# A change to a kernel

A Trainium2 kernel in raw Bass. Each change is traced through the code before it is run; then its result is given, and at the end why.

## The inputs

From the reference program:

~~~python
kernel_name = 'mk_audio_tower_d1_tok_audfeat512_r4_3da636'
_drawn_inputs = setup_inputs
def setup_inputs(seed: int=0):
    np.random.seed(seed)
    _w = jnp.asarray
    def _rec_inputs():
        import jax
        import jax.numpy as jnp
        _rk = jax.random.key(seed)
        x = -0.000392918 + 0.999932 * jax.random.normal(jax.random.fold_in(_rk, 1), (64, 125, 128), jnp.float32)
        return x
    x = _rec_inputs()
    def _L0_tok_setup():
        import jax, jax.numpy as jnp
        import numpy as np
        from jax import lax
        B, T, D = (32, 256, 128)
        UNITS, WINDOW = (128, 3)
        key = jax.random.key(seed)
        k1, k2 = jax.random.split(key)
        x = jax.random.normal(k1, (B, T, D), dtype=jnp.float32)
        kernel = jax.random.normal(k2, (WINDOW, D, UNITS * 3), dtype=jnp.float32) * 0.05
        return {'x': x, 'kernel': kernel}
    _L0_tok_all = _L0_tok_setup()
    _L0_tok_in = {k: v for k, v in _L0_tok_all.items() if k in ('kernel',)}
    del _L0_tok_all
    def _L0_attn_setup():
        import jax, jax.numpy as jnp
        import numpy as np
        BATCH, SEQ, CH, ORDER = (4, 2048, 128, 64)
        def _rtf_kernel(A, B, L):
            C = A.shape[0]
            a = jnp.concatenate([jnp.ones((C, 1), A.dtype), A], axis=-1)
            a_f = jnp.fft.rfft(a, n=L, axis=-1)
            b_f = jnp.fft.rfft(B, n=L, axis=-1)
            return jnp.fft.irfft(b_f / a_f, n=L, axis=-1)
        key = jax.random.key(seed)
        k1, k2, k3 = jax.random.split(key, 3)
        x = jax.random.normal(k1, (BATCH, SEQ, CH), dtype=jnp.float32)
        A = 0.01 * jax.random.normal(k2, (CH, ORDER), dtype=jnp.float32)
        B = 0.01 * jax.random.normal(k3, (CH, ORDER), dtype=jnp.float32)
        h0 = jnp.zeros((1,), dtype=jnp.float32)
        return {'x': x, 'A': A, 'B': B, 'h0': h0}
    _L0_attn_all = _L0_attn_setup()
    _L0_attn_in = {k: v for k, v in _L0_attn_all.items() if k in ('A', 'B', 'h0')}
    del _L0_attn_all
    def _L0_ffn_setup():
        import jax, jax.numpy as jnp
        import numpy as np
        TOP_K = 2
        key = jax.random.key(seed)
        k1, k2, k3, k4 = jax.random.split(key, 4)
        B, S, D, F, E = (4, 128, 128, 512, 16)
        hidden_states = jax.random.normal(k1, (B, S, D), dtype=jnp.float32)
        gate_weight = jax.random.normal(k2, (E, D), dtype=jnp.float32) * 0.02
        w1 = jax.random.normal(k3, (E, F, D), dtype=jnp.float32) * 0.02
        w2 = jax.random.normal(k4, (E, D, F), dtype=jnp.float32) * 0.02
        return {'hidden_states': hidden_states, 'gate_weight': gate_weight, 'w1': w1, 'w2': w2}
    _L0_ffn_all = _L0_ffn_setup()
    _L0_ffn_in = {k: v for k, v in _L0_ffn_all.items() if k in ('gate_weight', 'w1', 'w2')}
    del _L0_ffn_all
    return {'x': x, 'L0_tok_kernel': _L0_tok_in['kernel'], 'L0_attn_A': _L0_attn_in['A'], 'L0_attn_B': _L0_attn_in['B'], 'L0_attn_h0': _L0_attn_in['h0'], 'L0_ffn_gate_weight': _L0_ffn_in['gate_weight'], 'L0_ffn_w1': _L0_ffn_in['w1'], 'L0_ffn_w2': _L0_ffn_in['w2']}
def setup_inputs(seed=0):
    import zlib
    import numpy as np
    out = dict(_drawn_inputs(seed))
    spreads = {}
    factors = {'L0_attn_A': 5.213}
    for name, (base, spread) in spreads.items():
        noise = np.random.default_rng([zlib.crc32(name.encode()), seed]).standard_normal(out[name].shape)
        drawn = base * np.exp(spread * noise) if base else spread * noise
        out[name] = jnp.asarray(drawn.astype(out[name].dtype))
    for name, factor in factors.items():
        out[name] = (out[name] * factor).astype(out[name].dtype)
    return out
~~~

## The kernel

This version passes the check below. Parts that the changes do not touch are left out, as marked.

~~~python
from contextlib import ExitStack
import numpy as np
import concourse.bass as bass
from concourse import mybir
FP32 = mybir.dt.float32
FP32R = mybir.dt.float32r
BF16 = mybir.dt.bfloat16
I32 = mybir.dt.int32
ALU = mybir.AluOpType
ACT = mybir.ActivationFunctionType
AX = mybir.AxisListType
B, TIN, D = 64, 125, 128
WIN = 3
T = TIN - WIN + 1
ORDER = 64
NF = T // 2 + 1
E, FF = 16, 512
EPS = 1e-5
CB = 4
NCH = B // CB
CW = CB * T
XW = CB * TIN
NV = XW - WIN + 1
# ... lines 24 to 41 stand in the diff
NEG = -3.0e38
ARENA = 10128
def tables():
# ... lines 45 to 57 left out
def build(nc, x, wconv, fa, fb, h0, gate, w1, w2, dft, idft, code, rank, out, kpad, table):
    ctx = ExitStack()
    def sb(name, shape, dt=FP32):
        return ctx.enter_context(nc.sbuf_tensor(name, shape, dt))
    def pb(name):
        return ctx.enter_context(nc.psum_tensor(name, [128, 512], FP32))
    def sem(name):
# ... lines 65 to 75 stand in the diff
        wl = sb("wl", [128, WIN, 3 * D], FP32R)
        xh = sb("xh", [128, 2, XW], FP32R)
        xl = sb("xl", [128, 2, XW], FP32R)
        arena = sb("arena", [128, ARENA])
# ... lines 80 to 94 left out
        xin = carve(XBUF, CB, D)
# ... lines 96 to 104 left out
        x2T = carve(2, 4, T)
        L = carve(B, E)
# ... lines 107 to 115 left out
        small = carve(7, E)
        y = carve(2, E)
        at = E * FF
# ... lines 119 to 121 left out
        maskb = BIG[:, at:at + B * E // 2].bitcast(BF16)
        at += B * E // 2
        ohl = BIG[:, at:at + OBUF * 64].bitcast(BF16).rearrange("p (k n) -> p k n", k=OBUF)
        at += OBUF * 64
        ohh = BIG[:, at:at + OBUF * (NT // 2)].bitcast(BF16).rearrange("p (k n) -> p k n", k=OBUF)
        ohq = BIG[:, at + OBUF * (NT // 2):at + OBUF * (NT // 2) + 128].bitcast(BF16).rearrange("p (k n) -> p k n", k=2)
        S = OHS.rearrange("p a b e -> p (a b e)").rearrange("p (k f) -> p k f", k=4)
        RT = x2T.rearrange("p a b t -> p (a b) t")
        gl0 = gl[:, 0].rearrange("p c b -> p (c b)")
        gl1 = gl[:, 1].rearrange("p c b -> p (c b)")
        mx = gl0[:, 0:4 * B].rearrange("p (n b) -> p n b", n=4)
        pos = gl0[:, 4 * B:6 * B]
        wgt = gl1[:, 0:3 * B].rearrange("p (n b) -> p n b", n=3)
        idx = gl1[:, 3 * B:3 * B + NT].bitcast(I32)
# ... lines 136 to 144 stand in the diff
        ve1 = sb("ve1", [128, 2, CB])
        rs1 = sb("rs1", [128, 2, CB])
        mhalf = sb("mhalf", [128, HB])
        ident = sb("ident", [128, 128])
# ... lines 149 to 151 left out
        ab = XN[:, B - 1].rearrange("p (a n) -> p a n", a=2)
        gate_in = XN[0:E, B - 4]
        kp = H[:, B - 2:B].rearrange("p a n -> p (a n)")
        abT = XN[0:ORDER, B - 3:B - 1]
# ... lines 156 to 162 stand in the diff
        nmr = sb("nmr", [128, 2, HB])
        trib = sb("trib", [128, 128], BF16)
        oneb = sb("oneb", [128, 128], BF16)
        smi = sb("smi", [128, 2, E], I32)
        iotb = sb("iotb", [128, NT], BF16)
        rep = sb("rep", [E, 128])
        bmask = sb("bmask", [128, HB])
        onef = sb("onef", [128, 128])
        P = [pb(f"P{n}") for n in range(8)]
        PG, PX, PH, PR, PW = P[0:3], P[3], P[4], P[5:7], P[7]
        const_in = sem("const_in")
        wk_in = sem("wk_in")
        ab_in = sem("ab_in")
        x_in = [sem(f"x_in{n}") for n in range(XBUF)]
# ... lines 177 to 183 stand in the diff
        pool_const = sem("pool_const")
        pool_step = sem("pool_step")
# ... lines 186 to 189 left out
        wsplit = sem("wsplit")
# ... lines 191 to 206 left out
        conv_mm = sem("conv_mm")
# ... lines 208 to 218 left out
        route_step = sem("route_step")
        mask_ready = sem("mask_ready")
        prefix_mm = sem("prefix_mm")
# ... lines 222 to 226 left out
        onehot_pool = sem("onehot_pool")
        act_square = sem("act_square")
# ... lines 229 to 234 stand in the diff
        g_transposed = sem("g_transposed")
        GT_ready = sem("GT_ready")
        expert_mm = sem("expert_mm")
        silu_done = sem("silu_done")
# ... lines 239 to 241 left out
        R_ready = sem("R_ready")
        tail_mm = sem("tail_mm")
# ... lines 244 to 269 stand in the diff
                sp.dma_start(w1in[:, n], w1r[n]).then_inc(w1_in[n], 16)
            for c in range(2, NCH):
                sp.wait_ge(w1_transposed, c - 1)
                sp.dma_start(w1in[:, c % 2], w1r[c]).then_inc(w1_in[c % 2], 16)
# ... lines 274 to 281 stand in the diff
                sp.wait_ge(xn2_act, g + 1)
                for lo, hi in ((0, SPLIT), (SPLIT, T)):
                    sp.dma_start(tv[lo:hi, g * HB:(g + 1) * HB], XN[lo:hi, g * HB:(g + 1) * HB]).then_inc(table_out, 16)
            sp.wait_ge(table_out, 2 * NHB * 16)
            sp.wait_ge(x2_transposed, 2 * NHB)
            sp.dma_start(w2_sb, w2.rearrange("e d f -> d e f")).then_inc(w2_in, 16)
            sp.wait_ge(esum_clear, NHB)
            sp.dma_start(table[0:1, :], esum[0:1, 0:D]).then_inc(zero_out, 16)
            ov = out.rearrange("b t d -> t b d")
            for g in range(NHB):
                sp.wait_ge(mixed, 2 * (g + 1))
                for lo, hi in ((0, SPLIT), (SPLIT, T)):
                    sp.dma_start(ov[lo:hi, g * HB:(g + 1) * HB], H[lo:hi, g * HB:(g + 1) * HB]).then_inc(out_done, 16)
            sp.wait_ge(out_done, 2 * NHB * 16)
        @block.gpsimd
        def _(pool):
# ... lines 298 to 303 stand in the diff
                               pattern=[[-1, 128]], channel_multiplier=1).then_inc(ident_ok, 1)
            pool.affine_select(out=trib[:], in_=onef[:], compare_op=ALU.is_gt, fill=0.0, base=0,
                               pattern=[[1, 128]], channel_multiplier=-1)
            pool.affine_select(out=rep[:].rearrange("p (b e) -> p b e", b=HB),
                               in_=onef[0:E, :].rearrange("p (b e) -> p b e", b=HB),
                               compare_op=ALU.is_equal, fill=0.0, base=0,
                               pattern=[[0, HB], [-1, E]], channel_multiplier=1)
            pool.affine_select(out=bmask[:], in_=onef[:, 0:HB], compare_op=ALU.is_ge, fill=0.0, base=0,
                               pattern=[[-E, HB]], channel_multiplier=1).then_inc(pool_step, 1)
            pool.wait_ge(pool_step, 1)
            pool.affine_select(out=bmask[:], in_=bmask[:], compare_op=ALU.is_gt, fill=0.0, base=E,
                               pattern=[[E, HB]], channel_multiplier=-1)
            pool.iota(iotb[:], pattern=[[1, NT]], base=0, channel_multiplier=0,
                      allow_small_or_imprecise_dtypes=True).then_inc(pool_const, 1)
            def reverse(c, k):
                pool.wait_ge(cell_step, 3 * c + 3)
                cv, ov, dst = (a[:, k].rearrange("p (b t) -> p b t", b=CB) for a in (cc, og, hR))
                nc.gpsimd.tensor_tensor(dst[:, :, ::-1], cv, ov, ALU.mult).then_inc(hR_ready, 1)
# ... lines 322 to 334 left out
            for g in range(NHB):
# ... lines 336 to 340 left out
                pool.memset(esum[:, g * E * FF // NHB:(g + 1) * E * FF // NHB], 0.0).then_inc(esum_clear, 1)
# ... lines 342 to 349 left out
            pool.wait_ge(table_out, 2 * NHB * 16)
# ... lines 351 to 359 left out
        def _(pe):
            def x_transposes(c, k, nth):
                pe.wait_ge(x_in[k], 16 * (nth + 1))
                if not (isinstance(c, int) and c == 0):
                    pe.wait_ge(xl_ready, c)
                for q in range(CB):
                    mm = nc.tensor.transpose(PX[:, q * TIN:(q + 1) * TIN], xin[0:TIN, k, q], ident[0:TIN, 0:TIN])
                mm.then_inc(x_transposed, 1)
            def gates(c, k, first):
                pe.wait_ge(xl_ready, c + 1)
                for g in range(3):
                    if not first:
                        pe.wait_ge(gate_act, 3 * c - 3 + g + 1)
                    at, left = slice(g * D, (g + 1) * D), 3 * WIN
                    for w in range(WIN):
                        for wpart, xpart in ((wh, xh), (wh, xl), (wl, xh)):
                            left -= 1
                            mm = nc.tensor.matmul(PG[g][:, 0:NV], wpart[:, w, at], xpart[:, k, w:w + NV],
                                                  start=(left == 3 * WIN - 1), stop=(left == 0))
                    mm.then_inc(gate_mm, 1)
            def h_transposes(c, k, first, second):
# ... lines 381 to 388 left out
                for q in range(CB):
                    mm = nc.tensor.transpose(PR[k][0:T, q * D:(q + 1) * D], hR[:, k, q * T:(q + 1) * T], ident[:])
                mm.then_inc(h_transposed, 1)
            def w1_transposes(e, k, nth, first):
# ... lines 393 to 395 left out
                for q in range(4):
                    mm = nc.tensor.transpose(PW[:, q * 128:(q + 1) * 128], w1in[:, k, q], ident[:])
                mm.then_inc(w1_transposed, 1)
            def logits(n):
# ... lines 400 to 419 stand in the diff
                                      abT[:, which], start=True, stop=True)
            mm.then_inc(filt_mm, 1)
            x_transposes(2, 2, 0)
            gates(1, 1, False)
            pe.wait_ge(filt_step, FILT_LAST - 1)
            nc.tensor.matmul(PW[:, 0:T], fr[:, 10], idft_sb[:, 0:T], start=True, stop=False)
            nc.tensor.matmul(PW[:, 0:T], fr[:, 11], idft_sb[:, T:2 * T], start=False, stop=True).then_inc(filt_mm, 1)
# ... lines 427 to 429 left out
            for c in range(2, 4):
                x_transposes(c + 1, (c + 1) % XBUF, (c + 1) // XBUF)
                gates(c, c % 2, False)
                h_transposes(c - 1, (c - 1) % 2, False, c == 2)
                w1_transposes(c - 1, (c - 1) % 2, (c - 1) // 2, False)
            with pe.Fori(1, NCH // 4 - 1) as i:
                for k in range(4):
                    c = i * 4 + k
                    x_transposes(c + 1, (k + 1) % XBUF, i + (k + 1) // XBUF)
                    gates(c, k % 2, False)
                    h_transposes(c - 1, (k + 1) % 2, False, False)
                    w1_transposes(c - 1, (k + 1) % 2, i * 2 + (k + 1) // 2 - 1, False)
            for c in range(NCH - 4, NCH):
                if c + 1 < NCH:
                    x_transposes(c + 1, (c + 1) % XBUF, (c + 1) // XBUF)
                gates(c, c % 2, False)
                h_transposes(c - 1, (c - 1) % 2, False, False)
                w1_transposes(c - 1, (c - 1) % 2, (c - 1) // 2, False)
            h_transposes(NCH - 1, (NCH - 1) % 2, False, False)
# ... lines 449 to 462 stand in the diff
                pe.wait_ge(xn2_act, n // 2 + 1)
                if n >= 2:
                    pe.wait_ge(x2T_ready, n - 1)
                for q in range(4):
                    mm = nc.tensor.transpose(PR[n % 2][:, q * T:(q + 1) * T], XN[0:T, 4 * n + q], ident[0:T, 0:T])
                mm.then_inc(x2_transposed, 1)
                if n >= 1:
                    logits(n - 1)
# ... lines 471 to 481 stand in the diff
                    pe.wait_ge(onehot_act, share(n, ON_ACT) + 1)
                if n % OBUF in ON_POOL:
# ... lines 484 to 496 stand in the diff
                    pe.wait_ge(GT_ready, n - 1)
                nc.tensor.transpose(P[4 + k % 2][:, 0:SLOT], G[:, k], ident[:]).then_inc(g_transposed, 1)
            regs = [pe.alloc_register(f"pe_expert{k}") for k in range(UNROLL)]
            def experts_of(n):
                pe.load(regs, eid[0:1, bass.ds(n, UNROLL)])
            def expert(n, k, reg, first):
                e = pe.snap(regs[reg], min_val=0, max_val=E - 1)
                pe.wait_ge(GT_ready, n + 1)
                if not first:
# ... lines 506 to 518 stand in the diff
                    g_transpose(i * UNROLL + (k + 1), (k + 1) % GBUF, i * (UNROLL // GBUF) + (k + 1) // GBUF)
                    expert(i * UNROLL + k, k, k, False)
                g_transpose(i * UNROLL + UNROLL, 0, i * (UNROLL // GBUF) + UNROLL // GBUF)
                expert(i * UNROLL + (UNROLL - 1), UNROLL - 1, UNROLL - 1, False)
            rest = NT // UNROLL * UNROLL
            pe.load(regs[0:NT - rest], eid[0:1, rest:NT])
            for n in range(rest, NT):
                if n + 1 < NT:
                    g_transpose(n + 1, (n + 1) % GBUF, (n + 1) // GBUF)
                expert(n, n % UNROLL, n - rest, False)
            pe.wait_ge(esum_step, NT)
            for e in range(E):
                if e >= 4:
                    pe.wait_ge(y_step, e - 3)
                nc.tensor.matmul(P[e % 4][:, :], onef[:], esum[:, e * FF:(e + 1) * FF],
                                 start=True, stop=True).then_inc(hsum_mm, 1)
            pe.wait_ge(y_step, E + 1)
            nc.tensor.transpose(P[4][0:E, 0:128], y[:, 1, :], ident[:]).then_inc(tail_mm, 1)
# ... lines 537 to 542 stand in the diff
                    pe.wait_ge(mixed, n - 3)
                nc.tensor.matmul(P[n % 4][0:T, :], RT[:, n // 2, 0:T], yv[:, (n % 2) * 512:(n % 2 + 1) * 512],
                                 start=True, stop=True).then_inc(mix_mm, 1)
        @block.scalar
        def _(act):
            def gate_acts(c, k, first):
                for g, (dst, func) in enumerate(((zg, ACT.Tanh), (fg, ACT.Sigmoid), (og, ACT.Sigmoid))):
                    act.wait_ge(gate_mm, 3 * c + g + 1)
                    if not first and g == 0:
                        act.wait_ge(h_ready, c - 1)
                        act.wait_ge(hR_ready, c - 1)
                    src = PG[g][:, 0:XW].rearrange("p (b t) -> p b t", b=CB)[:, :, 0:T]
                    nc.scalar.activation(dst[:, k].rearrange("p (b t) -> p b t", b=CB), src, func).then_inc(gate_act, 1)
            def copy_xT(c, k, first):
                act.wait_ge(x_transposed, c + 1)
                if not first:
                    act.wait_ge(gate_mm, 3 * c - 3)
                nc.scalar.copy(xh[:, k], PX[:, 0:XW]).then_inc(xh_ready, 1)
            def copy_H(c):
                act.wait_ge(h_transposed, c + 1)
                nc.scalar.copy(H[0:T, bass.ds(c * CB, CB)].rearrange("p b c -> p (b c)") if not isinstance(c, int)
                               else H[0:T, c * CB:(c + 1) * CB].rearrange("p b c -> p (b c)"),
                               PH[0:T, :]).then_inc(H_ready, 1)
            def copy_w1T(e):
                act.wait_ge(w1_transposed, e + 1)
# ... lines 568 to 578 stand in the diff
            copy_w1T(0)
            act.wait_ge(filt_step, FILT_LAST)
            act.dma_start(kpad, kp[:]).then_inc(kpad_out, 16)
            for c in range(2, 4):
                copy_xT(c + 1, (c + 1) % 2, False)
# ... lines 584 to 593 stand in the diff
                    copy_xT(c + 1, (k + 1) % 2, False)
                    gate_acts(c, k % 2, False)
                    copy_H(c - 1)
                    copy_w1T(c - 1)
            for c in range(NCH - 4, NCH):
                if c + 1 < NCH:
                    copy_xT(c + 1, (c + 1) % 2, False)
                gate_acts(c, c % 2, False)
# ... lines 602 to 605 left out
            for g in range(NCG):
                act.wait_ge(conv_mm, g + 1)
# ... lines 608 to 611 left out
            for n in range(2 * NHB):
# ... lines 613 to 622 left out
                nc.scalar.copy(x2T[:, n % 2].rearrange("p b t -> p (b t)"), PR[n % 2][:, 0:4 * T]).then_inc(x2T_ready, 1)
            for h in range(2):
                act.wait_ge(logits_mm, (h + 1) * NHB)
                nc.scalar.copy(L[0:T, h * 32:(h + 1) * 32].rearrange("p b e -> p (b e)"), P[h][0:T, :]).then_inc(L_ready, 1)
# ... lines 627 to 630 left out
            for n in range(2 * B):
                if n % OBUF in ON_ACT:
                    m = share(n, ON_ACT)
                    if m >= 2:
                        act.wait_ge(onehot_act, m - 1)
                    nc.scalar.activation(ohq[0:T, m % 2], iotb[0:T, 0:128], ACT.Square,
                                         bias=nlo[0:T, n:n + 1]).then_inc(act_square, 1)
                    if n >= OBUF:
                        act.wait_ge(code_mm, n - OBUF + 1)
# ... lines 640 to 648 stand in the diff
                    act.wait_ge(expert_mm, n - 1)
                nc.scalar.copy(GT[:, k % 2], P[4 + k % 2][:, 0:SLOT]).then_inc(GT_ready, 1)
            def silu(n, k, first):
                act.wait_ge(expert_mm, n + 1)
                if not first:
                    act.wait_ge(esum_step, n - 3)
                nc.scalar.activation(S[:, k % 4], P[k % 4][:, :], ACT.Silu).then_inc(silu_done, 1)
            for n in range(12):
# ... lines 657 to 675 stand in the diff
        def _(dve):
            v = nc.vector
            def moments(st, m, ve, done, count, ready):
                v.tensor_tensor(m[:, 1], st[:, :, 1], st[:, :, 4], ALU.subtract)
                v.tensor_tensor(m[:, 2], st[:, :, 2], st[:, :, 5], ALU.add)
                v.tensor_tensor(m[:, 0], st[:, :, 1], st[:, :, 4], ALU.add).then_inc(done, 1)
                dve.wait_ge(done, count + 1)
                v.scalar_tensor_tensor(out=m[:, 1], in0=m[:, 1], scalar=0.25, in1=m[:, 1],
                                       op0=ALU.mult, op1=ALU.mult)
                v.tensor_scalar(m[:, 2], m[:, 2], 1.0 / D, EPS, ALU.mult, ALU.add).then_inc(done, 1)
                dve.wait_ge(done, count + 2)
                v.tensor_scalar(m[:, 0], m[:, 0], 0.5, None, ALU.mult).then_inc(done, 1)
                v.tensor_tensor(ve, m[:, 1], m[:, 2], ALU.add).then_inc(ready, 1)
            def cell(c, k):
                dve.wait_ge(gate_act, 3 * c + 3)
                if not (isinstance(c, int) and c < 2):
                    dve.wait_ge(hR_ready, c - 1)
                v.scalar_tensor_tensor(out=cc[:, k], in0=fg[:, k], scalar=-1.0, in1=zg[:, k],
                                       op0=ALU.add, op1=ALU.mult).then_inc(cell_step, 1)
                dve.wait_ge(cell_step, 3 * c + 1)
                v.memset(fg[:, k].rearrange("p (b t) -> p b t", b=CB)[:, :, 0:1], 0.0).then_inc(cell_step, 1)
                dve.wait_ge(cell_step, 3 * c + 2)
                v.tensor_tensor_scan(cc[:, k], fg[:, k], cc[:, k], 0.0, ALU.mult, ALU.subtract).then_inc(cell_step, 1)
                dve.wait_ge(cell_step, 3 * c + 3)
                if not (isinstance(c, int) and c < 2):
                    dve.wait_ge(h_transposed, c - 1)
                v.tensor_tensor(hT[:, k], cc[:, k], og[:, k], ALU.mult).then_inc(h_ready, 1)
# ... lines 703 to 709 left out
            def norm(c, k):
                dve.wait_ge(rstd1, c + 1)
                for q in range(CB):
                    at = c * CB + q
                    dst = XC[0:T, :, at] if isinstance(at, int) else XC[0:T, :, bass.ds(at, 1)].rearrange("p c a -> p (c a)")
                    a = v.tensor_scalar(dst, PR[k][0:T, q * D:(q + 1) * D], mm1[0:T, k, 0, q:q + 1], rs1[0:T, k, q:q + 1],
                                        ALU.subtract, ALU.mult)
# ... lines 717 to 720 left out
            dve.wait_ge(wk_in, 16)
            v.tensor_copy(wh[:], wk[:]).then_inc(wsplit, 1)
# ... lines 723 to 730 stand in the diff
                steps[0] += 1
                ins.then_inc(filt_step, 1)
                dve.wait_ge(filt_step, steps[0])
            dve.wait_ge(filt_mm, 2)
            fstep(v.tensor_copy(fr[:, 0:4].rearrange("p a c -> p (a c)"), PW[0:NF, :]))
            fstep(v.tensor_scalar(fr[:, 2], fr[:, 2], 1.0, None, ALU.add))
            fstep(v.tensor_tensor(fr[:, 4:6], fr[:, 2:4], fr[:, 2:4], ALU.mult))
            fstep(v.tensor_tensor(fr[:, 6], fr[:, 4], fr[:, 5], ALU.add))
            fstep(v.reciprocal(fr[:, 7], fr[:, 6]))
            v.tensor_tensor(fr[:, 4], fr[:, 0], fr[:, 2], ALU.mult)
            v.tensor_tensor(fr[:, 5], fr[:, 1], fr[:, 3], ALU.mult)
            v.tensor_tensor(fr[:, 8], fr[:, 1], fr[:, 2], ALU.mult)
            fstep(v.tensor_tensor(fr[:, 9], fr[:, 0], fr[:, 3], ALU.mult))
# ... lines 744 to 752 left out
            dve.wait_ge(pool_const, 1)
            dve.wait_ge(ab_in, 96)
            v.tensor_copy(kp[:, T:2 * T - 1], PW[:, 1:T])
            v.tensor_scalar(kp[:, T - 1:T], PW[:, 0:1], h0c[:, 0:1], None, ALU.add).then_inc(filt_step, 1)
# ... lines 757 to 780 left out
            with dve.Fori(0, NCG // 2) as i:
                for k in range(2):
# ... lines 783 to 785 left out
                    v.tensor_tensor(hv, hv, gl[0:T, k], ALU.add).then_inc(H_added, 1)
            dve.wait_ge(H_added, NCG)
            def norm2(g):
# ... lines 789 to 791 left out
                v.scalar_tensor_tensor(out=nmr[0:T, g % 2], in0=mm2[0:T, g % 2, 0], scalar=-1.0, in1=rs2[0:T, g % 2],
                                       op0=ALU.mult, op1=ALU.mult).then_inc(nmr_ready, 1)
# ... lines 794 to 798 left out
            for g in range(NHB):
                for q in range(HB):
                    a = v.bn_stats(st2[0:T, g % 2, q], H[0:T, g * HB + q])
# ... lines 802 to 806 left out
            norm2(NHB - 1)
            rs = [0]
            def step(ins):
# ... lines 810 to 815 stand in the diff
                return mx[0:T, n].unsqueeze(2).to_broadcast([T, B, E])
            rk = rank_sb[0:T].unsqueeze(1).to_broadcast([T, B, E])
            src = L
            for k in range(2):
                step(v.tensor_reduce(mx[0:T, k], src[0:T], AX.X, ALU.max))
                step(v.tensor_tensor(OH[k][0:T], src[0:T], per_b(k), ALU.is_equal))
                step(v.tensor_tensor(OH[k][0:T], OH[k][0:T], rk, ALU.mult))
                step(v.tensor_reduce(mx[0:T, 2 + k], OH[k][0:T], AX.X, ALU.max))
                step(v.tensor_tensor(OH[k][0:T], rk, per_b(2 + k), ALU.is_equal))
                if k == 0:
                    step(v.scalar_tensor_tensor(out=LW[0:T], in0=OH[0][0:T], scalar=NEG, in1=L[0:T],
                                                op0=ALU.mult, op1=ALU.add))
                    src = LW
# ... lines 829 to 836 stand in the diff
            flat = tot.rearrange("p e b -> p (e b)")
            step(v.tensor_tensor_scan(cum.rearrange("p e b -> p (e b)"), flat, flat, 0.0, ALU.add, ALU.max))
            step(v.tensor_copy(small[:, 0], cum[:, :, B - 1]))
            v.tensor_copy(small[:, 1, 0:1], small[:, 0, 0:1])
            step(v.tensor_tensor(small[:, 1, 1:E], small[:, 0, 1:E], small[:, 0, 0:E - 1], ALU.subtract))
            step(v.tensor_scalar(smi[:, 0], small[:, 1], float(SLOT - 1), None, ALU.add))
            step(v.tensor_scalar(smi[:, 1], smi[:, 0], 7, None, ALU.arith_shift_right))
            step(v.tensor_copy(small[:, 4], smi[:, 1]))
            step(v.tensor_tensor_scan(small[:, 2], small[:, 4], small[:, 4], 0.0, ALU.add, ALU.max))
            v.tensor_scalar(small[:, 3, 0:1], small[:, 0, 0:1], 0.0, None, ALU.mult)
            step(v.scalar_tensor_tensor(out=small[:, 3, 1:E], in0=small[:, 2, 0:E - 1], scalar=float(SLOT),
# ... lines 848 to 853 stand in the diff
                                    cum[0:T, :, h * 32:(h + 1) * 32].rearrange("p e b -> p b e"), ALU.add)
            step(a)
            for k in range(2):
                step(v.tensor_tensor(tot[0:T].rearrange("p e b -> p (e b)").rearrange("p (b e) -> p b e", b=B),
                                     LW[0:T], OH[k][0:T], ALU.mult))
                step(v.tensor_reduce(pos[0:T, k * B:(k + 1) * B],
                                     tot[0:T].rearrange("p e b -> p (e b)").rearrange("p (b e) -> p b e", b=B),
                                     AX.X, ALU.add))
            step(v.tensor_copy(posi[0:T, 0], pos[0:T]))
            v.tensor_scalar(posi[0:T, 1], posi[0:T, 0], 7, None, ALU.arith_shift_right)
            step(v.tensor_scalar(posi[0:T, 2], posi[0:T, 0], SLOT - 1, None, ALU.bitwise_and))
# ... lines 865 to 871 stand in the diff
                if n % OBUF not in ON_ACT + ON_POOL:
                    v.tensor_scalar(ohl[0:T, n % OBUF], iotb[0:T, 0:128], hilo[0:T, 1, n:n + 1], None, ALU.is_equal)
                v.tensor_scalar(ohh[0:T, n % OBUF, 0:NT], iotb[0:T], hilo[0:T, 0, n:n + 1], code_sb[0:T, n % B:n % B + 1],
                                ALU.is_equal, ALU.mult).then_inc(onehot, 1)
            dve.wait_ge(code_mm, 2 * B)
            step(v.tensor_scalar(idx[:], P[4][:, 0:NT].bitcast(I32), 16, None, ALU.arith_shift_right))
            step(v.tensor_scalar(idx[:], idx[:], float((127 - EXPO - 1) * 128), 0.0, ALU.subtract, ALU.max))
            step(v.tensor_scalar(idx2[:], idx[:], 7, None, ALU.arith_shift_right))
# ... lines 880 to 890 stand in the diff
                                     wgt[0:T, 1 + k].unsqueeze(2).to_broadcast([T, B, E]), ALU.mult))
            v.tensor_tensor(L[0:T], OH[0][0:T], OH[1][0:T], ALU.add).then_inc(R_ready, 1)
            step(v.tensor_scalar(small[:, 5], small[:, 1], 1.0, None, ALU.max))
            step(v.reciprocal(small[:, 6], small[:, 5]))
            dve.wait_ge(esum_clear, NHB)
            dve.wait_ge(eid_ready, 1)
            regs = [dve.alloc_register(f"dve_expert{k}") for k in range(UNROLL)]
            def accumulate(n, k, reg, first):
# ... lines 899 to 902 left out
                at = esum[:, bass.ds(e * FF, FF)]
                v.tensor_tensor(at, at, S[:, k % 4], ALU.add).then_inc(esum_step, 1)
# ... lines 905 to 907 left out
            with dve.Fori(1, NT // UNROLL) as i:
                dve.load(regs, eid[0:1, bass.ds(i * UNROLL, UNROLL)])
                for k in range(UNROLL):
                    accumulate(i * UNROLL + k, k, k, False)
            rest = NT // UNROLL * UNROLL
            dve.load(regs[0:NT - rest], eid[0:1, rest:NT])
            for n in range(rest, NT):
                accumulate(n, n, n - rest, False)
            dve.wait_ge(w2_in, 16)
            for e in range(E):
                dve.wait_ge(hsum_mm, e + 1)
                if e >= 1:
                    dve.wait_ge(y_step, e)
                v.tensor_tensor_reduce(out=junk[:], in0=w2_sb[:, e], in1=P[e % 4][:, :], scale=1.0, scalar=0.0,
# ... lines 922 to 927 stand in the diff
                v.tensor_tensor(hv, P[n % 4][0:T, :], hv, ALU.add).then_inc(mixed, 1)
_INS = ["x", "L0_tok_kernel", "L0_attn_A", "L0_attn_B", "L0_attn_h0", "L0_ffn_gate_weight", "L0_ffn_w1", "L0_ffn_w2"]
# ... lines 930 to 943 left out
    args.append(nc.dram_tensor("kpad", (D, KROW), FP32, kind="Internal").ap())
# ... lines 945 to 947 left out
~~~

## The check

Each version is built for the chip and then run in the instruction-level simulator with its race detector on. The run must end, and the outputs must be finite and agree with the reference within bounds. A version can fail by a data race, a semaphore race, a deadlock, NaN or inf, wrong values, a read of memory that it has not written, or a refusal by the build. The simulator fills memory that was never written with NaN and refuses most reads of bytes that still belong to an earlier tile.

## Change 1, to the kernel above

~~~diff
--- before.py
+++ after.py
@@ -24,18 +24,21 @@
 XBUF = 4
 CG = 8
 NCG = D // CG
-HQ = D // 4
+HP = 8
+NHP = D // HP
+HRES = 12
 KROW = 256
+WARM = 96
 HB = 8
 NHB = B // HB
-ACT_NORM = 5
+ACT_NORM = 3
 SLOT = 128
 NTOK = B * T
 NT = (2 * NTOK + E * (SLOT - 1)) // SLOT
 UNROLL = 12
 GBUF = 6
 OBUF = 8
-ON_ACT, ON_POOL = (1, 3, 5, 7), (2, 4, 6)
+ON_ACT, ON_POOL = (1, 4, 7), (2, 5, 6)
 assert NT % GBUF == 0 and NT <= 256
 SPLIT = 112
 EXPO = 32
@@ -65,11 +68,12 @@
         return ctx.enter_context(nc.semaphore(name))
     with ctx:
         BIG = sb("BIG", [128, 3 * E * FF // 2])
-        hank = BIG[:, 0:3 * HQ * T].rearrange("p (q c t) -> p q c t", q=3, c=HQ)
+        hank = BIG[:, 0:HRES * HP * T].rearrange("p (q c t) -> p q c t", q=HRES, c=HP)
         esum = BIG[:, 0:E * FF]
         w1T = sb("w1T", [128, E * FF])
         H = sb("H", [128, B, D])
         XN = sb("XN", [128, B, D])
+        XF = XN[:].rearrange("p b c -> p (b c)")
         XC = XN[:].rearrange("p b c -> p (b c)").rearrange("p (c b) -> p c b", c=D)
         w2_sb = XN[:].rearrange("p b c -> p (b c)").rearrange("p (e f) -> p e f", e=E)
         wh = sb("wh", [128, WIN, 3 * D], FP32R)
@@ -136,9 +140,9 @@
         junk = gl0
         idx2 = GT.rearrange("p k s -> p (k s)")[:, 0:NT].bitcast(I32)
         lw = LW.rearrange("p b e -> p (b e)")
-        eidf = lw[0:1, 0:2 * NT].rearrange("p (a n) -> p a n", a=2)
-        eid = lw[0:1, 2 * NT:3 * NT].bitcast(I32)
-        yT = lw[0:E, 3 * NT:3 * NT + D]
+        ends = gl1[0:E - 1, 3 * B + NT:3 * B + 2 * NT]
+        eid = lw[0:1, 0:NT].bitcast(I32)
+        yT = lw[0:E, NT:NT + D]
         ybd = cum.rearrange("p e b -> p (e b)").rearrange("p (b d) -> p b d", b=HB)
         st1 = sb("st1", [128, 2, CB, 6])
         mm1 = sb("mm1", [128, 2, 3, CB])
@@ -156,7 +160,7 @@
         code_sb = sb("code_sb", [128, B])
         rank_sb = sb("rank_sb", [128, E])
         h0c = sb("h0c", [128, 1])
-        gateT = sb("gateT", [128, E])
+        gateT = sb("gateT", [128, WARM])
         mm2 = sb("mm2", [128, 2, 3, HB])
         ve2 = sb("ve2", [128, 2, HB])
         rs2 = sb("rs2", [128, 2, HB])
@@ -177,7 +181,7 @@
         w1_in = [sem(f"w1_in{n}") for n in range(2)]
         w2_in = sem("w2_in")
         kpad_out = sem("kpad_out")
-        hank_in = [sem(f"hank_in{n}") for n in range(4)]
+        hank_in = [sem(f"hank_in{n}") for n in range(NHP)]
         table_out = sem("table_out")
         zero_out = sem("zero_out")
         out_done = sem("out_done")
@@ -229,6 +233,8 @@
         L_ready = sem("L_ready")
         code_mm = sem("code_mm")
         idx_ready = sem("idx_ready")
+        ends_ready = sem("ends_ready")
+        eid_mm = sem("eid_mm")
         eid_ready = sem("eid_ready")
         esum_clear = sem("esum_clear")
         gathered = [sem(f"gathered{n}") for n in range(GBUF)]
@@ -244,26 +250,28 @@
         tail_ev = sem("tail_ev")
         mix_mm = sem("mix_mm")
         mixed = sem("mixed")
+        ybd_dve = sem("ybd_dve")
         xr = x.rearrange("(n b) t d -> n t b d", b=CB)
         w1r = w1.rearrange("e (q p) d -> e p q d", p=128)
         FILT_EV, FILT_LAST = 4, 12
         def share(n, mine):
             return sum(m % OBUF in mine for m in range(n))
         def hankel(q):
-            return bass.AP(kpad.tensor, q * HQ * KROW, [[1, 128], [KROW, HQ], [1, T]])
+            return bass.AP(kpad.tensor, q * HP * KROW, [[1, 128], [KROW, HP], [1, T]])
         block = ctx.enter_context(nc.Block())
         @block.sync
         def _(sp):
             sp.dma_start(xin[0:TIN, 0], xr[0]).then_inc(x_in[0], 16)
             sp.dma_start(wk[:], wconv.rearrange("w d n -> d w n")).then_inc(wk_in, 16)
-            for n in range(1, XBUF):
-                sp.dma_start(xin[0:TIN, n], xr[n]).then_inc(x_in[n], 16)
+            sp.dma_start(xin[0:TIN, 1], xr[1]).then_inc(x_in[1], 16)
             sp.dma_start(ab[:, 0], fa).then_inc(ab_in, 16)
             sp.dma_start(ab[:, 1], fb).then_inc(ab_in, 16)
             sp.dma_start(dft_sb[:], dft).then_inc(ab_in, 16)
             sp.dma_start(idft_sb[:], idft).then_inc(ab_in, 16)
             sp.dma_start(h0c[:], bass.AP(h0.tensor, 0, [[0, 128], [1, 1]])).then_inc(ab_in, 16)
             sp.dma_start(gate_in[:], gate).then_inc(ab_in, 16)
+            for n in range(2, XBUF):
+                sp.dma_start(xin[0:TIN, n], xr[n]).then_inc(x_in[n], 16)
             sp.dma_start(code_sb[:], code).then_inc(const_in, 16)
             sp.dma_start(rank_sb[:], rank).then_inc(const_in, 16)
             for n in range(2):
@@ -274,8 +282,13 @@
                 if c + 2 < NCH and c + 2 >= XBUF:
                     sp.wait_ge(x_transposed, c + 3 - XBUF)
                     sp.dma_start(xin[0:TIN, (c + 2) % XBUF], xr[c + 2]).then_inc(x_in[(c + 2) % XBUF], 16)
-            sp.wait_ge(conv_mm, HQ // CG)
-            sp.dma_start(hank[:, 0], hankel(3)).then_inc(hank_in[3], 16)
+                if c == 3:
+                    sp.wait_ge(kpad_out, 16)
+                for q in range(max(c - 3, 0), min(c - 2, HRES)):
+                    sp.dma_start(hank[:, q], hankel(q)).then_inc(hank_in[q], 16)
+            for q in range(HRES, NHP):
+                sp.wait_ge(conv_mm, (q - HRES + 1) * HP // CG)
+                sp.dma_start(hank[:, q % HRES], hankel(q)).then_inc(hank_in[q], 16)
             tv = table[1:, :].rearrange("(b t) d -> t b d", t=T)
             for g in range(NHB):
                 sp.wait_ge(xn2_ready, g + 1)
@@ -298,6 +311,7 @@
             pool.memset(onef[:], 1.0)
             pool.memset(oneb[:], 1.0)
             pool.memset(mhalf[:], -0.5)
+            pool.memset(gateT[:], 0.0)
             pool.memset(kp[:], 0.0).then_inc(pool_const, 1)
             pool.wait_ge(pool_const, 1)
             pool.affine_select(out=ident[:], in_=onef[:], compare_op=ALU.is_equal, fill=0.0, base=0,
@@ -400,20 +414,22 @@
                 pe.wait_ge(x2T_ready, n + 1)
                 bank, at = P[n // 8], (n % 8) * 64
                 for q in range(4):
-                    mm = nc.tensor.matmul(bank[0:T, at + q * E:at + (q + 1) * E], x2T[:, n % 2, q], gateT[:],
+                    lo = at + q * E
+                    m = min(WARM, 512 - lo)
+                    mm = nc.tensor.matmul(bank[0:T, lo:lo + m], x2T[:, n % 2, q], gateT[:, 0:m],
                                           start=True, stop=True)
                 mm.then_inc(logits_mm, 1)
             pe.wait_ge(ident_ok, 1)
             pe.wait_ge(pool_const, 2)
             x_transposes(0, 0, 0)
+            pe.wait_ge(wsplit, 2)
+            gates(0, 0, True)
+            x_transposes(1, 1, 0)
             pe.wait_ge(ab_in, 96)
             for n in range(2):
                 nc.tensor.transpose(PW[0:ORDER, n * 128:(n + 1) * 128], ab[:, n], ident[:])
             mm = nc.tensor.transpose(PW[:, 256:256 + E], gate_in[:], ident[0:E, 0:E])
             mm.then_inc(filt_mm, 1)
-            x_transposes(1, 1, 0)
-            pe.wait_ge(wsplit, 2)
-            gates(0, 0, True)
             pe.wait_ge(filt_ev, 1)
             for n, which in enumerate((1, 1, 0, 0)):
                 mm = nc.tensor.matmul(PW[0:NF, n * 128:(n + 1) * 128], dft_sb[:, n * NF:(n + 1) * NF],
@@ -449,14 +465,14 @@
             w1_transposes(NCH - 1, (NCH - 1) % 2, (NCH - 1) // 2, False)
             pe.wait_ge(xn1_ready, NCH)
             for g in range(NCG):
-                if g % (HQ // CG) == 0:
-                    pe.wait_ge(hank_in[g * CG // HQ], 16)
+                pe.wait_ge(hank_in[g * CG // HP], 16)
                 if g >= 3:
                     pe.wait_ge(gelu_done, g - 2)
                 for j in range(CG):
                     c = g * CG + j
-                    mm = nc.tensor.matmul(PG[g % 3][0:T, j * B:(j + 1) * B], hank[0:T, c // HQ % 3, c % HQ], XC[0:T, c],
-                                          start=True, stop=True)
+                    n = WARM if j < CG - 1 else B
+                    mm = nc.tensor.matmul(PG[g % 3][0:T, j * B:j * B + n], hank[0:T, c // HP % HRES, c % HP],
+                                          XF[0:T, c * B:c * B + n], start=True, stop=True)
                 mm.then_inc(conv_mm, 1)
             for n in range(2 * NHB):
                 pe.wait_ge(xn2_ready, n // 2 + 1)
@@ -471,11 +487,14 @@
             logits(2 * NHB - 1)
             pe.wait_ge(mask_ready, 1)
             for h in range(2):
-                nc.tensor.matmul(P[h][0:T, :], trib[0:T, 0:T], maskb[0:T, h * 512:(h + 1) * 512], start=True, stop=True)
-            for h in range(2):
                 mm = nc.tensor.matmul(P[2 + h][0:128, :], oneb[0:T, :], maskb[0:T, h * 512:(h + 1) * 512],
                                       start=True, stop=True)
+                mm.then_inc(prefix_mm, 1)
+            for h in range(2):
+                mm = nc.tensor.matmul(P[h][0:T, :], trib[0:T, 0:T], maskb[0:T, h * 512:(h + 1) * 512], start=True, stop=True)
             mm.then_inc(prefix_mm, 1)
+            pe.wait_ge(ends_ready, 1)
+            nc.tensor.matmul(P[5][0:1, 0:NT], onef[0:E - 1, 0:1], ends[:], start=True, stop=True).then_inc(eid_mm, 1)
             for n in range(2 * B):
                 pe.wait_ge(onehot, n + 1)
                 if n % OBUF in ON_ACT:
@@ -484,13 +503,6 @@
                     pe.wait_ge(onehot_pool, share(n, ON_POOL) + 1)
                 mm = nc.tensor.matmul(P[4][:, 0:NT], ohl[0:T, n % OBUF], ohh[0:T, n % OBUF, 0:NT], start=(n == 0), stop=(n == 2 * B - 1))
                 mm.then_inc(code_mm, 1)
-            pe.wait_ge(R_ready, 1)
-            for g in range(NHB):
-                if g >= 2:
-                    pe.wait_ge(tail_ev, g - 1)
-                mm = nc.tensor.transpose(P[6 + g % 2][:, 0:T], L[0:T, g * HB:(g + 1) * HB].rearrange("p b e -> p (b e)"),
-                                         ident[0:T, 0:T])
-                mm.then_inc(tail_mm, 1)
             def g_transpose(n, k, nth):
                 pe.wait_ge(gathered[k], 16 * (nth + 1))
                 if not (isinstance(n, int) and n < 2):
@@ -506,13 +518,19 @@
                     pe.wait_ge(silu_done, n - 3)
                 nc.tensor.matmul(P[k % 4][:, :], GT[:, k % 2], w1T[:, bass.ds(e * FF, FF)],
                                  start=True, stop=True).then_inc(expert_mm, 1)
-            pe.wait_ge(tail_ev, NHB)
             pe.wait_ge(eid_ready, 1)
             experts_of(0)
             g_transpose(0, 0, 0)
             for n in range(1, UNROLL + 1):
                 g_transpose(n, n % GBUF, n // GBUF)
                 expert(n - 1, n - 1, n - 1, n - 1 < 4)
+            pe.wait_ge(R_ready, 1)
+            for g in range(NHB):
+                if g >= 2:
+                    pe.wait_ge(tail_ev, g - 1)
+                mm = nc.tensor.transpose(P[6 + g % 2][:, 0:T], L[0:T, g * HB:(g + 1) * HB].rearrange("p b e -> p (b e)"),
+                                         ident[0:T, 0:T])
+                mm.then_inc(tail_mm, 1)
             with pe.Fori(1, NT // UNROLL) as i:
                 experts_of(i * UNROLL)
                 for k in range(UNROLL - 1):
@@ -537,6 +555,7 @@
             pe.wait_ge(tail_ev, NHB + 1)
             nc.tensor.matmul(P[5][:, 0:128], rep[:], yT[:], start=True, stop=True).then_inc(tail_mm, 1)
             pe.wait_ge(tail_ev, NHB + 2)
+            pe.wait_ge(ybd_dve, 1)
             yv = ybd[:].rearrange("p b d -> p (b d)")
             for n in range(2 * NHB):
                 if n >= 4:
@@ -568,11 +587,12 @@
                 nc.scalar.copy(w1T[:, bass.ds(e * FF, FF)] if not isinstance(e, int) else w1T[:, e * FF:(e + 1) * FF],
                                PW[:, :]).then_inc(w1T_ready, 1)
             copy_xT(0, 0, True)
+            gate_acts(0, 0, True)
+            copy_xT(1, 1, True)
             act.wait_ge(filt_mm, 1)
-            nc.scalar.copy(gateT[:], PW[:, 256:256 + E])
+            act.wait_ge(pool_const, 1)
+            nc.scalar.copy(gateT[:, 0:E], PW[:, 256:256 + E])
             nc.scalar.copy(abT[:].rearrange("p a c -> p (a c)"), PW[0:ORDER, 0:256]).then_inc(filt_ev, 1)
-            copy_xT(1, 1, True)
-            gate_acts(0, 0, True)
             copy_xT(2, 0, False)
             gate_acts(1, 1, True)
             copy_H(0)
@@ -584,10 +604,6 @@
                 gate_acts(c, c % 2, False)
                 copy_H(c - 1)
                 copy_w1T(c - 1)
-                if c == 2:
-                    act.wait_ge(kpad_out, 16)
-                    for q in range(3):
-                        act.dma_start(hank[:, q], hankel(q)).then_inc(hank_in[q], 16)
             with act.Fori(1, NCH // 4 - 1) as i:
                 for k in range(4):
                     c = i * 4 + k
@@ -640,9 +656,6 @@
                     act.wait_ge(act_square, m + 1)
                     nc.scalar.activation(ohl[0:T, n % OBUF], ohq[0:T, m % 2], ACT.Relu, bias=1.0,
                                          scale=-1.0).then_inc(onehot_act, 1)
-            for g in range(NHB):
-                act.wait_ge(tail_mm, g + 1)
-                nc.scalar.copy(RT[:, g, 0:T], P[6 + g % 2][:, 0:T]).then_inc(tail_ev, 1)
             def copy_GT(n, k, first):
                 act.wait_ge(g_transposed, n + 1)
                 if not first:
@@ -657,19 +670,25 @@
                 copy_GT(n, n, n < 2)
                 if n >= 2:
                     silu(n - 2, n - 2, n - 2 < 4)
-            with act.Fori(1, NT // 12) as i:
-                for k in range(12):
-                    copy_GT(i * 12 + k, k, False)
-                    silu(i * 12 + (k - 2), (k - 2) % 12, False)
+            for n in range(UNROLL, UNROLL + 1):
+                copy_GT(n, n, False)
+                silu(n - 2, n - 2, False)
+                silu(n - 1, n - 1, False)
+            for g in range(NHB):
+                act.wait_ge(tail_mm, g + 1)
+                nc.scalar.copy(RT[:, g, 0:T], P[6 + g % 2][:, 0:T]).then_inc(tail_ev, 1)
+            with act.Fori(1, NT // UNROLL) as i:
+                for k in range(UNROLL):
+                    copy_GT(i * UNROLL + (k + 1), k + 1, False)
+                    silu(i * UNROLL + k, k, False)
             for n in range(NT // UNROLL * UNROLL, NT):
-                copy_GT(n, n, False)
-                silu(n - 2, (n - 2) % 12, False)
-            for n in range(NT - 2, NT):
-                silu(n, n % 12, False)
+                if n + 1 < NT:
+                    copy_GT(n + 1, n + 1, False)
+                silu(n, n % UNROLL, False)
             act.wait_ge(tail_mm, NHB + 1)
             nc.scalar.copy(yT[:], P[4][0:E, 0:128]).then_inc(tail_ev, 1)
             act.wait_ge(tail_mm, NHB + 2)
-            for b in range(HB):
+            for b in range(HB // 2):
                 a = nc.scalar.mul(ybd[:, b], P[5][:, 0:128], bmask[:, b:b + 1])
             a.then_inc(tail_ev, 1)
         @block.vector
@@ -723,8 +742,8 @@
             dve.wait_ge(wsplit, 1)
             v.tensor_tensor(wl[:], wk[:], wh[:].bitcast(FP32), ALU.subtract).then_inc(wsplit, 1)
             low_part(0, 0)
+            cell(0, 0)
             low_part(1, 1)
-            cell(0, 0)
             low_part(2, 0)
             steps = [0]
             def fstep(ins):
@@ -810,6 +829,7 @@
                 rs[0] += 1
                 ins.then_inc(route_step, 1)
                 dve.wait_ge(route_step, rs[0])
+            dve.wait_ge(pool_const, 2)
             dve.wait_ge(L_ready, 2)
             dve.wait_ge(const_in, 32)
             def per_b(n):
@@ -829,8 +849,8 @@
             v.tensor_tensor(wgt[0:T, 0], mx[0:T, 0], mx[0:T, 1], ALU.subtract).then_inc(diff_ready, 1)
             v.tensor_tensor(maskb[0:T].rearrange("p (b e) -> p b e", b=B), OH[0][0:T], OH[1][0:T],
                             ALU.add).then_inc(mask_ready, 1)
-            dve.wait_ge(prefix_mm, 1)
             for h in range(2):
+                dve.wait_ge(prefix_mm, h + 1)
                 a = v.tensor_copy(tot[:, :, h * 32:(h + 1) * 32],
                                   P[2 + h][:, :].rearrange("p (b e) -> p e b", b=32))
             step(a)
@@ -848,6 +868,10 @@
                                         in1=small[:, 0, 0:E - 1], op0=ALU.mult, op1=ALU.subtract))
             step(v.tensor_tensor(cum[:], cum[:], tot[:], ALU.subtract))
             step(v.tensor_tensor(cum[:], cum[:], small[:, 3].unsqueeze(2).to_broadcast([128, E, B]), ALU.add))
+            step(v.tensor_tensor(y[0:E, 0], small[0:E, 2], ident[0:E, 0:E], ALU.mult))
+            step(v.tensor_reduce(small[0:E, 4, 0:1], y[0:E, 0], AX.X, ALU.add))
+            v.tensor_scalar(ends[:], iotb[0:E - 1, :], small[0:E - 1, 4, 0:1], None, ALU.is_ge).then_inc(ends_ready, 1)
+            dve.wait_ge(prefix_mm, 3)
             for h in range(2):
                 a = v.tensor_tensor(LW[0:T, h * 32:(h + 1) * 32],
                                     P[h][0:T, :].rearrange("p (b e) -> p b e", b=32),
@@ -865,7 +889,8 @@
             v.tensor_scalar(nlo[0:T], posi[0:T, 2], -1.0, None, ALU.mult)
             v.tensor_copy(hilo[0:T], posi[0:T, 1:3]).then_inc(hilo_ready, 1)
             dve.wait_ge(hilo_ready, 1)
-            dve.wait_ge(pool_const, 2)
+            dve.wait_ge(eid_mm, 1)
+            v.tensor_copy(eid[:], P[5][0:1, 0:NT]).then_inc(eid_ready, 1)
             for n in range(2 * B):
                 if n >= OBUF:
                     dve.wait_ge(code_mm, n - OBUF + 1)
@@ -880,11 +905,6 @@
             step(v.scalar_tensor_tensor(out=idx[:], in0=idx2[:], scalar=float(T - 128), in1=idx[:],
                                         op0=ALU.mult, op1=ALU.add))
             v.tensor_scalar(idx[:], idx[:], float(T - 1), 0.0, ALU.subtract, ALU.max).then_inc(idx_ready, 1)
-            step(v.memset(eidf[:], 0.0))
-            for e in range(E - 1):
-                step(v.scalar_tensor_tensor(out=eidf[:, (e + 1) % 2], in0=iotb[0:1, :], scalar=small[0:1, 2, e:e + 1],
-                                            in1=eidf[:, e % 2], op0=ALU.is_ge, op1=ALU.add))
-            v.tensor_copy(eid[:], eidf[:, (E - 1) % 2]).then_inc(eid_ready, 1)
             dve.wait_ge(wgt_ready, 1)
             for k in range(2):
                 step(v.tensor_tensor(OH[k][0:T], OH[k][0:T],
@@ -922,6 +942,10 @@
                                        op0=ALU.mult, op1=ALU.add, accum_out=y[:, 0, e:e + 1]).then_inc(y_step, 1)
             dve.wait_ge(y_step, E)
             v.tensor_tensor(y[:, 1], y[:, 0], small[:, 6], ALU.mult).then_inc(y_step, 1)
+            dve.wait_ge(tail_mm, NHB + 2)
+            for b in range(HB // 2, HB):
+                a = v.tensor_scalar(ybd[:, b], P[5][:, 0:128], bmask[:, b:b + 1], None, ALU.mult)
+            a.then_inc(ybd_dve, 1)
             for n in range(2 * NHB):
                 dve.wait_ge(mix_mm, n + 1)
                 hv = H[0:T, 4 * n:4 * (n + 1)].rearrange("p b c -> p (b c)")
~~~

### Trace

1. Hunks in order.
   - Constants: HQ becomes HP=8, NHP=16, HRES=12; WARM=96; ACT_NORM 5 to 3; ON_ACT (1,4,7); ON_POOL (2,5,6).
   - `hank` gets 12 slots of 8 channels; `XF` is a flat view of XN.
   - `eidf` goes, `ends` appears in gl1, and `eid` and `yT` move inside lw.
   - `gateT` grows to 96 columns and is cleared by Pool.
   - New semaphores: 16 `hank_in`, `ends_ready`, `eid_mm`, `ybd_dve`.
   - SP: x loads reordered; hankel loads move from the ACT queue to SP with the `kpad_out` wait.
   - PE: wider logits and conv matmuls, prologue reordered, prefix matmuls reordered, eid matmul on P[5], R transposes moved behind expert 11.
   - ACT: prologue reordered, RT copies moved behind silu 11, loop rephased, half of `ybd`.
   - DVE: `cell(0,0)` earlier, `pool_const` 2 wait earlier, three prefix waits, ends chain, `eid` copy, other half of `ybd`.

2. hank size and loads. 12*8*123 = 11808 floats against BIG's 3*16*512/2 = 12288, so it fits. `range(max(c - 3, 0), min(c - 2, HRES))` gives q=0 at c=3, q=1 at c=4, q=11 at c=14 and nothing at c=15. Then q=12 waits conv_mm 1 and reuses slot 0, read by group 0; q=15 waits conv_mm 4 for slot 3. PE waits `hank_in[g]` for each g. Closed.

3. ACT lost its `kpad_out` wait. Can `copy_H(15)` overwrite `kp = H[:, B - 2:B]` while the DMA reads it? SP waits `kpad_out` at c=3 and loads x chunk 15 at c=13; `x_in`, the PE transposes, the gates and the h transposes lead from there to `h_transposed` 16, on which `copy_H(15)` waits. Ordered. Does SP stall for ever at c=3? The kpad store needs the filter steps, which need x chunks 0 to 2 only, all issued at the start. No cycle.

4. Prologue. PE: x(0), gates(0), x(1), filter transposes. ACT: xT(0), gate_acts(0), xT(1), filter copies. DVE: low(0), cell(0), low(1), low(2). gates(0) needs xl_ready 1, from low(0), which needs xT(0). cell(0) needs gate_act 3. x(1) needs xl_ready 1. low(1) needs the xT(1) copy, which follows gate_acts(0). x(2) needs xl_ready 2 and PE's filter work, which needs filt_ev 1 from ACT. The orders agree and no wait points backwards.

5. gateT. Pool's memset precedes the `kp` memset that increments pool_const; ACT waits pool_const 1 before writing columns 0:16, and PE waits filt_ev 1. For logits, n=0 q=0 writes columns 0:96, real values in 0:16 and zeros after; q=1 overwrites from 16. At n=7 q=3, lo=496 and m=16. Every later start overwrites, so the final bank is right.

6. Conv. j=0 writes columns 0:96, then j=1 starts at 64 with start=True and replaces the spill. j=6 covers 384:480 and j=7 covers 448:512. The XF read stays within the next channel, already normalised. Values hold.

7. Prefix. P[2] gives count 1, P[3] count 2, the trib pair count 3. DVE reads P[2] and P[3] after 1 and 2, while PE writes P[0] and P[1]; those are read after count 3. No shared bank.

8. ends. `y[0:E,0] = small[0:E,2] * ident` leaves end_e on partition e; the reduce puts it in small[e,4,0], whose old value the scan has consumed with a step wait. DVE reads ident and iotb after pool_const 2, which follows both on Pool. The columns are 330:468 of gl1's 512, clear of wgt and idx. PE sums 15 rows of 0/1 into P[5][0:1,0:138], giving the number of ends ≤ n, the expert id. P[5]'s x2T readers finished before the last logits. The eid copy overwrites LW only after the last step that reads LW. PE waits eid_ready before `g_transpose` reaches P[5]. Closed.

9. Loop phase on ACT. Prologue: copies 0..12, silus 0..11. i=1: copies 13..24, silus 12..23. i=10: copies to 132, silus to 131. Rest: copies 133..137, silus 132..137. PE's order g(n+1), expert(n) matches. PE transposes 12 before it turns to R, so ACT reaches its tail copies; PE's `tail_ev` waits and ACT's `tail_mm` waits alternate. No deadlock.

10. The moved R block took away `pe.wait_ge(tail_ev, NHB)` and `pe.wait_ge(R_ready, 1)` from in front of expert 0. What did they guard? `S = OHS.rearrange(...)` puts four 512-column silu buffers over OHS, 2*64*16 = 2048 floats. By its name and its (a b e) shape, OHS is the storage of OH[0] and OH[1]; the definition of OH is in the lines left out. After `idx_ready`, DVE still runs `dve.wait_ge(wgt_ready, 1)`, multiplies each OH[k] in place by wgt, then computes `L = OH[0] + OH[1]` with R_ready.

11. Is silu(0) ordered behind that? It waits `expert_mm` 1 and, with first=True, nothing else. expert(0) waits GT_ready 1; copy_GT(0) waits g_transposed 1; g_transpose(0) waits gathered[0] and eid_ready. The gather needs the indices, hence idx_ready, which comes before the OH multiplications on DVE. The gather lines are left out, but no printed wait in this chain mentions R_ready. Silus 0 to 3 fill S[:,0..3], the whole of OHS, with no wait on DVE: `n - 1 < 4` also frees experts 0 to 3. Formerly every expert came after all eight R transposes, so after R_ready. Now ACT writes S[:,0] while DVE may still read and write OH[0]: an unordered write against a read and a write, and R would be corrupted if the silu came first. The first wait on DVE, `esum_step` 1 at silu(4), is too late.

12. The tail. ACT waits tail_mm NHB+2 and reads P[5] for ybd[0:4]; DVE waits the same count and reads P[5] for ybd[4:8]. The outputs are disjoint and PE waits both tail_ev and ybd_dve. But two engines read one bank and the same quadrants with nothing between them. The Trainium skill's PSUM page says ScalarE-read with VectorE-read of the same bank and quadrant raises PSUM_COLLISION. Whether the detector flags two reads is not shown, but this is a second unordered bank access.

13. Weighing. The counts, shapes and waits for hankel, logits, ends and the rephased loop hold. The removed guard leaves silu 0 to 3 unordered against DVE's use of OH in the shared OHS memory, which comes first in the run; the ACT/DVE reads of P[5] follow at the tail. Both are data races. The reservation is the unseen definition of OH and the unseen gather waits. The forecast is a data race at S over OHS.

Verdict before the run: it fails with a data race (chance of passing: 17 in 100).

### Result

The version failed with a data race.

~~~text
RaceCondition: Single-core race (core 0)
WRITE(BIG) without proper synchronization with prior op READ(BIG) which is DVE instruction #716, but this WRITE is only synchronized with DVE instructions through #713.
Prior Instruction I-5027 : DVE TensorTensor wait:S[route_step]>=37 out=[dt.float32@arena_set+2008:[[10128, 123], [1, 1024]]] in=[dt.float32@BIG_set+8192:[[12288, 123], [1, 1024]], dt.float32@BIG_set+9216:[[12288, 123], [1, 1024]]] op=AluOpType.add  update:S[R_ready]++1
Current Instruction I-3624 : ACT Activation wait:S[expert_mm]>=1 out=[dt.float32@BIG_set+8192:[[12288, 128], [1, 512]]] in=[dt.float32@P0_set:[[512, 128], [1, 512]], 0, 1, 0] func=ActivationFunctionType.Silu  update:S[silu_done]++1
~~~

## Trying a fix

Steps 10 and 11 found this fault. DVE #716 is `L = OH[0] + OH[1]`, reading BIG+8192 and +9216 and raising `R_ready`; ACT I-3624 is silu(0), writing 512 columns at BIG+8192 behind only `expert_mm` 1. `R_ready` must again precede the experts. The separate P[5] overlap of step 12 is mended too.

~~~diff
--- before.py
+++ after.py
@@ -520,4 +520,5 @@
                                  start=True, stop=True).then_inc(expert_mm, 1)
             pe.wait_ge(eid_ready, 1)
+            pe.wait_ge(R_ready, 1)
             experts_of(0)
             g_transpose(0, 0, 0)
@@ -525,5 +526,4 @@
                 g_transpose(n, n % GBUF, n // GBUF)
                 expert(n - 1, n - 1, n - 1, n - 1 < 4)
-            pe.wait_ge(R_ready, 1)
             for g in range(NHB):
                 if g >= 2:
@@ -943,5 +943,5 @@
             dve.wait_ge(y_step, E)
             v.tensor_tensor(y[:, 1], y[:, 0], small[:, 6], ALU.mult).then_inc(y_step, 1)
-            dve.wait_ge(tail_mm, NHB + 2)
+            dve.wait_ge(tail_ev, NHB + 2)
             for b in range(HB // 2, HB):
                 a = v.tensor_scalar(ybd[:, b], P[5][:, 0:128], bmask[:, b:b + 1], None, ALU.mult)
~~~

PE now passes `R_ready` before transpose 0 and expert 0, so every silu follows the last OH access, while the R transposes stay behind expert 11. The parent also waited there for `R_ready`, so no new cycle is expected. At the tail DVE reads P[5] only after ACT's last read; ACT does not wait on DVE there. What remains is a second fault behind the first, perhaps in the left-out gather lines or the rephased loop. Chance of passing: 85 in 100.

The patched version passed the check.

The pass confirms that the moved `R_ready` wait orders silu 0 behind DVE's `L` sum; the patched version was not run on a chip. It cures the fault with more order than needed: transposes 0 and 1 and their GT copies wait too. At the tail DVE's `tail_ev` wait gives up the overlap of the two `ybd` halves. No run tested either hunk alone, so the `P[5]` hunk is not proven.

## Why change 1 failed

The deciding rule is in the code and message: a write into shared storage must be ordered, directly or through other engines, after every earlier read and write of the same bytes, and an order that reaches only an earlier instruction of the engine that makes them does not give that. The Trainium skill's architecture page calls unsynchronised access to the same memory a real hazard, so a chip could compute wrong gate weights if the silu came early (not run). Before the change, PE's waits on `R_ready` 1 and `tail_ev` NHB stood ahead of expert 0.

The trace in hindsight. The forecast was right. Steps 10 and 11 decided it and hold: the removed waits, S over OHS, and silu(0) with `expert_mm` 1 as its own wait. Step 13 calls both findings data races, while the `P[5]` pair is two reads, which is a bank collision and no data race. The recounts agree: NT = 17776 // 128 = 138, silus 12 to 131 in the loop, 132 to 137 after it, hankel slots 12 * 8 * 123 = 11808.

Step 10 rested on the unseen definition of OH; the message's offsets confirm it. Step 11 rested on unseen gather lines; the message shows that nothing in them covered the read. Step 12's doubt, whether the checker objects to two engines reading `P[5]`, stays open: the failing run stopped earlier, and the patched version lets DVE read only after ACT. The skill's PSUM page makes it a PSUM_COLLISION on the chip where the two reads overlap in time.

To carry over. When a block is moved later on one engine, list the waits that leave with it and check every buffer laid over older storage, here S over OHS, especially the first trips whose reuse waits are skipped by a `first` flag.
